# A change to a kernel

A Trainium2 kernel in raw Bass. Each change is traced through the code before it is run; then its result is given, and at the end why.

## The inputs

From the reference program:

~~~python
kernel_name = 'mk_decoder_preln_d2_seqx_r4_00baa5'
~~~

The reference program's inputs, by name, type and shape:

~~~text
x: float32 [2, 1024, 256]
ctx_768: float32 [2, 154, 192]
L0_attn_w_q: float32 [16, 16]
L0_attn_b_q: float32 [16, 16]
L0_attn_phi_q: float32 [16, 16]
L0_attn_w_k: float32 [16, 16]
L0_attn_b_k: float32 [16, 16]
L0_attn_phi_k: float32 [16, 16]
L0_attn_w_v: float32 [16, 16]
L0_attn_b_v: float32 [16, 16]
L0_attn_w_out: float32 [256]
L0_attn_b_out: float32 [256]
L0_xattn_ln1_g: float32 [256]
L0_xattn_ln1_b: float32 [256]
L0_xattn_ln2_g: float32 [192]
L0_xattn_ln2_b: float32 [192]
L0_xattn_Wq: float32 [256, 256]
L0_xattn_bq: float32 [256]
L0_xattn_Wk: float32 [192, 256]
L0_xattn_bk: float32 [256]
L0_xattn_Wv: float32 [192, 256]
L0_xattn_bv: float32 [256]
L0_xattn_Wo: float32 [256, 256]
L0_xattn_bo: float32 [256]
L0_ffn_gate_weight: float32 [8, 256]
L0_ffn_e_score_correction_bias: float32 [8]
L0_ffn_gate_proj: float32 [8, 128, 256]
L0_ffn_up_proj: float32 [8, 128, 256]
L0_ffn_down_proj: float32 [8, 256, 128]
L1_attn_q_w: float32 [256, 256]
L1_attn_q_b: float32 [256]
L1_attn_k_w: float32 [256, 256]
L1_attn_k_b: float32 [256]
L1_attn_v_w: float32 [256, 512]
L1_attn_v_b: float32 [512]
L1_attn_g_w: float32 [256, 512]
L1_attn_g_b: float32 [512]
L1_attn_o_w: float32 [512, 256]
L1_attn_o_b: float32 [256]
L1_xattn_Wq: float32 [256, 512]
L1_xattn_Wk: float32 [192, 512]
L1_xattn_Wv: float32 [192, 512]
L1_xattn_Wo: float32 [512, 256]
L1_xattn_bo: float32 [256]
L1_ffn_k0: bool [512, 1024]
L1_ffn_k1: bool [1024, 1024]
L1_ffn_k2: bool [1024, 256]
L1_ffn_s0: float32 []
L1_ffn_s1: float32 []
L1_ffn_s2: float32 []
~~~

## The kernel

This version passes the check below. Parts that the changes do not touch are left out, as marked.

~~~python
from contextlib import ExitStack
import itertools
import math
import numpy as np
import concourse.bass as bass
from concourse import mybir
from concourse.alu_op_type import AluOpType as ALU
ACT = mybir.ActivationFunctionType
F32 = mybir.dt.float32
F16 = mybir.dt.float16
BF16 = mybir.dt.bfloat16
U8 = mybir.dt.uint8
U32 = mybir.dt.uint32
AX_X = mybir.AxisListType.X
P = 128
B, S, D = 2, 1024, 256
NT = B * S // P
# ... lines 18 to 43 left out
        self.eng, self.sem, self.base, self.seen = eng, sem, 0, 0
# ... lines 45 to 51 left out
        self.before = self.base + self.seen
# ... lines 53 to 56 left out
def wait(eng, sem, n):
    if not (isinstance(n, int) and n <= 0):
        eng.wait_ge(sem, n)
QUADS, SLOTS, EXPS = 8, 9, 12
RING = 24
ROOT2 = math.sqrt(2.0)
QUADS, SLOTS, EXPS = 8, 9, 12
RING = 24
ROOT2 = math.sqrt(2.0)
QUADS, SLOTS, EXPS = 8, 9, 12
RING = 24
ROOT2 = math.sqrt(2.0)
PER_RADIAN = TABLE / (2 * math.pi)
QUADS, SLOTS, EXPS = 8, 9, 12
RING = 24
ROOT2 = math.sqrt(2.0)
PER_RADIAN = TABLE / (2 * math.pi)
QUADS, SLOTS, EXPS = 8, 9, 12
RING = 24
ROOT2 = math.sqrt(2.0)
PER_RADIAN = TABLE / (2 * math.pi)
def table_attention(nc, x, ins, early):
    with ExitStack() as ctx:
        sb = lambda n, s, d=F32: ctx.enter_context(nc.sbuf_tensor(f"t_{n}", s, d))
        signals = ctx.enter_context(Signals(nc))
        sem = lambda n: signals.new(f"t_{n}")
        ps = lambda n, s, d=F32: ctx.enter_context(nc.psum_tensor(f"t_{n}", s, d))
        ident = sb("ident", [P, P])
# ... lines 85 to 93 left out
        pT = sb("pT", [P, RING, 512])
# ... lines 95 to 129 left out
        GROUPS = QUADS // 2
# ... lines 131 to 217 left out
        def _(v):
# ... lines 219 to 226 left out
            def variances(b):
# ... lines 228 to 230 left out
                s0, s1, s2, s3 = (sm[:, k, tiles] for k in range(4))
# ... lines 232 to 235 left out
                v.scalar_tensor_tensor(s3, s1, 1.0 / D, s0, ALU.mult, ALU.add).then_inc(var_ready, 1)
# ... lines 237 to 243 left out
            def normalise(t0, t1, done):
                for t in range(t0, t1):
                    v.tensor_scalar(xn[:, t], x[:, t, :], sm[:, 2, t:t + 1], sm[:, 4, t:t + 1],
                                    ALU.subtract, ALU.mult).then_inc(done, 1)
# ... lines 248 to 328 left out
            def copy_o(g, j):
                v.wait_ge(weighed, SLOTS * g + LAST_SLOT[j] + 1)
# ... lines 331 to 346 left out
            def pre_o(n):
                t0, tiles, c0, wide = place_of(n)
# ... lines 349 to 356 left out
            def post_o(n):
                t0, tiles, c0, wide = place_of(n)
# ... lines 359 to 455 left out
        def _(a):
# ... lines 457 to 493 left out
            def copy_o(g, j):
                a.wait_ge(weighed, SLOTS * g + LAST_SLOT[j] + 1)
                if g:
                    a.wait_ge(ot_turned, 2 * (g - 1) + j + 1)
                a.copy(oT[:, j, :], ot[j][:]).then_inc(ot_copied, 1)
# ... lines 499 to 507 left out
            for h in range(2):
# ... lines 509 to 514 left out
                for c, (w, parts) in enumerate(((cosines, cos_parts), (sines, sin_parts))):
                    a.wait_ge(formed, 2 * h + 1 + c)
                    a.copy(parts[:, :, 0, 512 * h:512 * h + 512], piece(w)).then_inc(rounded, 1)
# ... lines 518 to 634 left out
CTX, CK = 154, 192
# ... lines 636 to 639 left out
class Rows:
    RING = 4
    def __init__(self, nc, ctx, signals, name, x, room):
        sb = lambda n, s, d=F32: ctx.enter_context(nc.sbuf_tensor(f"{name}_{n}", s, d))
        sem = lambda n: signals.new(f"{name}_{n}")
# ... lines 645 to 696 left out
    def high(self, a, n):
        if n % 2 == 0:
            a.wait_ge(self.nm_ready, n // 2 + 1)
        for t in (2 * n, 2 * n + 1):
            wait(a, self.turned, t - self.RING + 1)
            a.activation(self.xh[:, t % self.RING, 0, :], self.x[:, t, :], ACT.Identity, bias=self.sm[:, 0, t:t + 1], scale=self.sm[:, 3, t:t + 1]).then_inc(self.xh_ready, 1)
    def low(self, v, own, n):
# ... lines 704 to 706 left out
        for t in (2 * n, 2 * n + 1):
            v.wait_ge(own.sem, own.base + own.seen - 1 + t % 2)
            v.wait_ge(self.xh_ready, t + 1)
            wait(v, self.turned, t - self.RING + 1)
            v.tensor_tensor(self.xh[:, t % self.RING, 1, :], self.xn[:, t % 2, :], self.xh[:, t % self.RING, 0, :], ALU.subtract).then_inc(self.xn_ready, 1)
# ... lines 712 to 717 left out
    def copy(self, a, t, d):
        a.wait_ge(self.turned, t + 1)
        a.copy(self.tile(t), d.rearrange("p (c k) -> p c k", c=4)).then_inc(self.xT_ready, 1)
QSCALE = (512 // 8) ** -0.5 / WGAIN
class Opening:
    SPANS, FIRST = ((0, 4), (4, 10), (10, NT)), 2
    def __init__(self, signals, x, room):
        sem = lambda n: signals.new(f"op_{n}")
# ... lines 726 to 729 left out
        self.ident = room[:, 1280:1280 + P]
        self.qT = room[:, 1408:2432].rearrange("p (t c k) -> p t c k", t=2, c=4)
# ... lines 732 to 762 left out
    def normalise(self, a, t):
        a.wait_ge(self.nm_ready, 1 + sum(t >= n for n, _ in self.SPANS[1:]))
        wait(a, self.x_turned, t - 1)
        a.activation(self.xn[:, t % 2, :], self.x[:, t, :], ACT.Identity, bias=self.sm[:, 0, t:t + 1], scale=self.sm[:, 3, t:t + 1]).then_inc(self.normed, 1)
# ... lines 767 to 774 left out
    def high(self, a, t, ps):
        a.wait_ge(self.x_turned, t + 1)
        a.copy(self.xT[:, t % 2, 0:2, :], ps[:, 0:D].rearrange("p (c k) -> p c k", c=2)).then_inc(self.x_high, 1)
# ... lines 778 to 780 left out
    def project(self, t_, t, keys, psq):
        if t >= self.FIRST:
            t_.wait_ge(self.q_copied, t)
        t_.wait_ge(self.x_split, t + 1)
        for ec in range(4):
            for c in range(2):
                for px, pw in ((0, 0), (0, 1), (1, 0)):
                    last = t_.matmul(psq[:, P * ec:P * ec + P], keys.wq16[:, pw, c, P * ec:P * ec + P], self.xT[:, t % 2, 2 * px + c, :],
                                     start=(ec + c + px + pw == 0), stop=(c + px == 2), skip_group_check=True)
        last.then_inc(self.q_ready, 1)
    def copy_q(self, a, t, psq):
        a.wait_ge(self.q_ready, t + 1)
        a.mul(self.qT[:, t % 2].rearrange("p c k -> p (c k)"), psq[:], QSCALE).then_inc(self.q_copied, 1)
class Early:
    def __init__(self, nc, ctx, signals):
        sb = lambda n, s, d=F32: ctx.enter_context(nc.sbuf_tensor(f"ce_{n}", s, d))
# ... lines 797 to 822 left out
class Keys:
    NH, SLOTS = 8, 10
# ... lines 825 to 829 left out
        sb = lambda n, s, d=F32: ctx.enter_context(nc.sbuf_tensor(f"ck_{n}", s, d))
        sem = lambda n: signals.new(f"ck_{n}")
        self.kT = sb("kT", [P, 4, B * CTX])
# ... lines 833 to 852 left out
        self.ident = ahead.ident
        self.cT, self.ps = cT, psum
# ... lines 855 to 902 left out
        ps = self.ps[:, i % 2, :]
# ... lines 904 to 920 left out
    def step_high(self, a, i):
        kind, c = self.STEPS[i]
        a.wait_ge(self.prod, i + 1)
        if kind == "k":
            a.mul(self.kT[:, c, :], self.ps[:, i % 2, 0:B * CTX], 1.0 / WGAIN).then_inc(self.k_used, 1)
# ... lines 926 to 934 left out
    def step_product(self, t_, i):
        mm = t_.matmul
        kind, c = self.STEPS[i]
        ps = self.ps[:, i % 2, :]
# ... lines 939 to 971 left out
def single_attention(nc, x, ins, lent, keys, ahead, early, routes):
    SCALE = E1 ** -0.5
    PAIRS, RINGS = NT // 2, 4
    SPANS = ((0, 4), (4, 10), (10, NT))
    CHUNKS = ((0, P), (P, P), (2 * P, B * CTX - 2 * P))
    LO = Keys.LO_ROW
    THREE = ((0, 0), (0, 1), (1, 0))
    with ExitStack() as ctx:
        sb = lambda n, s, d=F32: ctx.enter_context(nc.sbuf_tensor(f"c0_{n}", s, d))
        signals = ctx.enter_context(Signals(nc))
        sem = lambda n: signals.new(f"c0_{n}")
        ps = lambda n, s, d=F32: ctx.enter_context(nc.psum_tensor(f"c0_{n}", s, d))
# ... lines 984 to 998 left out
        mx, rec = sb("mx", [P, 2, 2]), sb("rec", [P, 2, 2, 2])
        pn = sb("pn", [P, 2, 2, 2, P])
        pT = sb("pT", [P, 2, 2, 4, P], F16)
# ... lines 1002 to 1004 left out
        psx, pss, pst, pso, extra = ps("psx", [P, 512]), ps("pss", [P, 2, 512]), ps("pst", [P, 512]), ps("pso", [P, 512]), ps("extra", [P, 512])
        keys.borrow(ahead, early.cT, ps("keys", [P, 2, 512]))
        ident = keys.ident
# ... lines 1008 to 1018 left out
        scored, max_ready, exp_done, rec_ready, p_turned, p_high, p_split = (
            sem(n) for n in ("scored", "max_ready", "exp_done", "rec_ready", "p_turned", "p_high", "p_split"))
        out_ready, x_done = sem("out_ready"), sem("x_done")
# ... lines 1022 to 1030 left out
        A_BANK = [pst[:, 0:B * CTX], pso[:, 0:B * CTX]]
        VO_BANK = extra[:]
        def inside(p):
            return 0 <= p < PAIRS
        def two(a):
            return a.rearrange("p (b k) -> p b k", b=B)
        def tokens(k):
            c0, n = CHUNKS[k]
            return (pss[0:n, 0, 0:CK], extra[0:n, 0:CK], pss[0:n, 1, 0:CK])[k], n
        def back(c):
            return pst[:, 0:B * CTX] if c == 0 else pso[0:CK - P, 0:B * CTX]
# ... lines 1042 to 1056 left out
        def _(g):
# ... lines 1058 to 1073 left out
            g.memset(pn[:, :, :, 1, :], 0.0).then_inc(made, 1)
# ... lines 1075 to 1087 left out
        def _(v):
# ... lines 1089 to 1129 left out
            def x_low(p):
                if inside(p):
                    v.wait_ge(x_high, p + 1)
                    v.tensor_tensor(xT[:, p % RINGS, 2:4, :], psx[:].rearrange("p (c k) -> p c k", c=2), xT[:, p % RINGS, 0:2, :], ALU.subtract).then_inc(x_split, 1)
            def maxima(p):
                if inside(p):
                    v.wait_ge(scored, p + 1)
                    wait(v, exp_done, p - 1)
                    v.tensor_reduce(mx[:, p % 2, :], two(pss[:, p % 2, 0:2 * CTX]), AX_X, ALU.max, negate=True).then_inc(max_ready, 1)
            def shares(p):
                if inside(p):
                    q = p % 2
                    v.wait_ge(exp_done, p + 1)
                    wait(v, x_done, p - 1)
                    L(v.tensor_scalar(rec[:, q, 0], pn[:, q, :, 1, REST], XSCALE, None, ALU.mult))
                    v.reciprocal(rec[:, q, 1], rec[:, q, 0]).then_inc(rec_ready, 1)
            def p_low(p):
                if inside(p):
                    q = p % 2
                    v.wait_ge(p_high, p + 1)
                    v.tensor_tensor(pT[:, q, 1].rearrange("p s k -> p (s k)"), pst[:], pT[:, q, 0].rearrange("p s k -> p (s k)"), ALU.subtract).then_inc(p_split, 1)
            def add(p):
                if inside(p):
                    v.wait_ge(out_ready, p + 1)
                    v.wait_ge(rec_ready, p + 1)
                    for i in range(2):
                        t = 2 * p + i
                        last = v.scalar_tensor_tensor(x[:, t, :], pso[:, D * i:D * i + D], rec[:, p % 2, 1, i:i + 1], x[:, t, :], ALU.mult, ALU.add)
                    last.then_inc(x_done, 1)
            def woven(s):
                if s in WEIGH_OUT:
                    vo_low(WEIGH_OUT.index(s))
# ... lines 1162 to 1189 left out
            x_low(0)
# ... lines 1191 to 1204 left out
            v.scalar_tensor_tensor(row[r], extra[r, 0:B * CTX], SCALE, row_high[r], ALU.mult, ALU.subtract).then_inc(row_ready, 1)
            offsets(1)
            x_low(1)
            keys.low_of(v, 2)
            keys.low_of(v, 3)
            for s in STEPS:
# ... lines 1211 to 1213 left out
                p_low(s - 1)
                maxima(s + 1)
                if s >= 0:
                    x_low(s + 2)
# ... lines 1218 to 1243 left out
        def _(a):
# ... lines 1245 to 1247 left out
            def normalise(p):
                if inside(p):
                    a.wait_ge(nm_ready, 1 + sum(2 * p >= t0 for t0, _ in SPANS[1:]))
                    wait(a, x_turned, p - 1)
                    for t in (2 * p, 2 * p + 1):
                        a.activation(xn[:, t % 4, :], x[:, t, :], ACT.Identity, bias=sm[:, 0, t:t + 1], scale=sm[:, 3, t:t + 1]).then_inc(normed, 1)
            def high_x(p):
                if inside(p):
                    a.wait_ge(x_turned, p + 1)
                    wait(a, scored, p - RINGS + 1)
                    a.copy(xT[:, p % RINGS, 0:2, :], psx[:].rearrange("p (c k) -> p c k", c=2)).then_inc(x_high, 1)
# ... lines 1259 to 1264 left out
            def exps(p):
                if inside(p):
                    q = p % 2
                    a.wait_ge(max_ready, p + 1)
                    a.wait_ge(made, 6)
                    wait(a, p_turned, p - 1)
                    wait(a, rec_ready, p - 1)
                    for i in range(2):
                        flat = pn[:, q, i].rearrange("p s k -> p (s k)")
                        last = a.activation(flat[:, 0:CTX], pss[:, q, CTX * i:CTX * i + CTX], ACT.Exp, bias=mx[:, q, i:i + 1], scale=1.0, accum_out=flat[:, CTX:CTX + 1])
                    last.then_inc(exp_done, 1)
            def high_p(p):
                if inside(p):
                    a.wait_ge(p_turned, p + 1)
                    wait(a, out_ready, p - 1)
                    a.copy(pT[:, p % 2, 0].rearrange("p s k -> p (s k)"), pst[:]).then_inc(p_high, 1)
            def woven(s):
                if s in WEIGH_OUT:
                    b = WEIGH_OUT.index(s)
# ... lines 1284 to 1290 left out
            normalise(0)
# ... lines 1292 to 1296 left out
            normalise(1)
# ... lines 1298 to 1305 left out
            a.copy(c16[:, 0, 0, :], full[:, 0, :]).then_inc(c_high, 1)
# ... lines 1307 to 1319 left out
            a.mul(row_high[r], extra[r, 0:B * CTX], SCALE).then_inc(row_hi, 1)
            a.mul(row[0:1], extra[0:1, 0:B * CTX], SCALE).then_inc(row_hi, 1)
            high_x(1)
            normalise(2)
# ... lines 1324 to 1326 left out
            for s in STEPS:
                woven(s)
                exps(s + 1)
# ... lines 1330 to 1332 left out
                high_p(s)
                high_x(s + 3)
                normalise(s + 4)
# ... lines 1336 to 1346 left out
                if s in (7, 8):
                    for t in (2 * s - 14, 2 * s - 13):
                        routes.copy(a, t, TURNED[t % 2])
# ... lines 1350 to 1352 left out
        def _(t_):
            mm = t_.matmul
            def parted(d, pairs):
                todo = [(l[:, pl], r[:, pr]) for l, r in pairs for pl, pr in THREE]
                for n, (l, r) in enumerate(todo):
                    last = mm(d, l, r, start=(n == 0), stop=(n == len(todo) - 1))
                return last
            def turn_x(p):
                if inside(p):
                    t_.wait_ge(normed, 2 * p + 2)
                    wait(t_, x_split, p)
                    for c in range(2):
                        for i in range(2):
                            last = t_.transpose(psx[:, 2 * P * c + P * i:2 * P * c + P * i + P], xn[:, (2 * p + i) % 4, P * c:P * c + P], ident[:])
                    last.then_inc(x_turned, 1)
            def project(n):
                w = wk16 if n < 2 else wv16
                c = n % 2
                if n == 0:
                    t_.wait_ge(c_split, 2)
                    t_.wait_ge(in_split, 4)
                    t_.wait_ge(c_mid, 1)
                    t_.wait_ge(c_ends, 2)
                if n >= 2:
                    t_.wait_ge(in_split, 4)
                    t_.wait_ge(a_split, n - 1)
                parted(KV_BANK[n], [(w[0:r, :, ch, P * c:P * c + P], c16[0:r, :, ch, :]) for ch, r in ((0, P), (1, CK - P))]).then_inc(kv_made, 1)
            def score(p):
                if inside(p):
                    b, q, r = p // (PAIRS // B), p % 2, p % RINGS
                    t_.wait_ge(x_split, p + 1)
                    wait(t_, exp_done, p - 1)
                    for i in range(2):
                        d = pss[:, q, CTX * i:CTX * i + CTX]
                        for c in range(2):
                            for px, pw in THREE:
                                mm(d, xT[:, r, 2 * px + c, P * i:P * i + P], A[:, pw, c, b, :], start=(i + c + px + pw == 0), stop=False, skip_group_check=True)
                        last = mm(d, one16[:], row[:, CTX * b:CTX * b + CTX], start=False, stop=True, skip_group_check=True)
                    last.then_inc(scored, 1)
            def turn_p(p):
                if inside(p):
                    t_.wait_ge(exp_done, p + 1)
                    wait(t_, p_split, p)
                    if p == 0:
                        t_.wait_ge(kv_split, 3)
                    for k in range(4):
                        last = t_.transpose(pst[:, P * k:P * k + P], pn[:, p % 2, k // 2, k % 2, :], ident[:])
                    last.then_inc(p_turned, 1)
            def output(p):
                if inside(p):
                    b, q = p // (PAIRS // B), p % 2
                    t_.wait_ge(p_split, p + 1)
# ... lines 1405 to 1407 left out
                    for i in range(2):
                        for k in range(2):
                            for pa, pw in THREE:
                                last = mm(pso[:, D * i:D * i + D], pT[:, q, pa, 2 * i + k, :], VO[:, pw, b, k, :],
                                          start=(i + k + pa + pw == 0), stop=(k + pa == 2), skip_group_check=True)
                    last.then_inc(out_ready, 1)
            def woven(s):
                if s in WEIGH_OUT:
                    weigh_out(WEIGH_OUT.index(s))
                for i in WOVEN.get(s, ()):
                    keys.step_product(t_, i)
            def weigh_out(b):
# ... lines 1420 to 1428 left out
                for n, (ec, (pv, pw)) in enumerate((ec, pp) for ec in range(2) for pp in THREE):
                    mm(d[:, 0:D], v16[:, pv, ec, CTX * b:CTX * b + P], wo16[:, pw, ec, :], start=(n == 0), stop=(n == 5), skip_group_check=True)
                mm(d[:, D:2 * D], keys.pick, bo16[:], start=False, stop=False, skip_group_check=True)
                for n, (ec, (pv, pw)) in enumerate((ec, pp) for ec in range(2) for pp in THREE):
                    last = mm(d[0:REST, D:2 * D], v16[:, pv, ec, CTX * b + P:CTX * b + CTX], wo16[:, pw, ec, :], start=False, stop=(n == 5), skip_group_check=True)
# ... lines 1434 to 1436 left out
            for k, (c0, n) in enumerate(CHUNKS):
                d, _ = tokens(k)
                t_.transpose(d[:, 0:P], early.cT[:, 0, c0:c0 + n], ident[:])
                last = t_.transpose(d[:, P:CK], early.cT[0:CK - P, 1, c0:c0 + n], ident[0:CK - P, 0:CK - P])
                if k:
                    last.then_inc(c_turned, 1)
            turn_x(0)
            t_.wait_ge(c_mid, 1)
            t_.wait_ge(c_ends, 2)
            for c, r in ((0, P), (1, CK - P)):
                for k, (c0, n) in enumerate(CHUNKS):
                    last = t_.transpose(back(c)[:, c0:c0 + n], cn[0:n, k, P * c:P * c + r], ident[0:n, 0:n])
# ... lines 1449 to 1452 left out
            for ec in range(2):
                for dc in range(2):
                    last = mm(extra[:, 500 + ec:501 + ec], wq[:, dc, P * ec:P * ec + P], early.gain[:, dc, 1:2], start=(ec + dc == 0), stop=(dc == 1), skip_group_check=True)
            last.then_inc(qb_made, 1)
            project(0)
            project(1)
            turn_x(1)
            t_.wait_ge(kv_split, 2)
            t_.wait_ge(in_split, 5)
            for c in range(2):
                parted(A_BANK[c], [(wqT16[:, :, ec, P * c:P * c + P], k16[:, :, ec, :]) for ec in range(2)]).then_inc(a_made, 1)
            t_.wait_ge(qb_ready, 1)
            for ec in range(2):
                last = mm(extra[0:LO + 1, 0:B * CTX], qb[:, ec, :], kfull[:, ec, :], start=(ec == 0), stop=(ec == 1))
# ... lines 1467 to 1470 left out
            for s in STEPS:
                score(s + 1)
                output(s - 2)
                if s == -1:
                    project(2)
                    project(3)
                woven(s)
                turn_p(s)
                turn_x(s + 3)
                if s == 7:
                    t_.wait_ge(lent.made, 5)
                    t_.wait_ge(vo_split, 2)
                    t_.wait_ge(x_split, PAIRS)
                if s in (7, 8):
                    for t in (2 * s - 14, 2 * s - 13):
                        routes.turn(t_, t, TURNED[t % 2], lent.id16, t - 1)
                if s == 9:
                    routes.logit(t_, 0, psl)
def headed_attention(nc, x, ins, keys, signs, rows, opening):
    NH, SLOTS = Keys.NH, Keys.SLOTS
# ... lines 1491 to 1497 stand in the diff
        sem = lambda n: signals.new(f"c1_{n}")
        ps = lambda n, s, d=F32: ctx.enter_context(nc.psum_tensor(f"c1_{n}", s, d))
        x_split = opening.x_split
# ... lines 1501 to 1514 stand in the diff
        STEPS = range(-1, NT + 4)
        def inside(t):
# ... lines 1517 to 1526 stand in the diff
            def weigh_rest(t):
# ... lines 1528 to 1534 stand in the diff
            own.link(g.memset(pn[:, :, NH, Keys.ONE_AT:Keys.ONE_AT + 1], 1.0))
            signs.identity(g, own)
            for s in STEPS:
                weigh_rest(s - 1)
                if s == 2:
                    opening.power(g, 2)
                signs.on_gpsimd(g, own, s)
                if s == 1:
                    rows.constants(g)
                if s in (10, 14):
                    rows.power(g, (s - 10) // 4)
        @block.vector
        def _(v):
            own = Tally(v, s_v)
            L = own.link
            def x_low(t):
                if inside(t) and t >= opening.FIRST:
                    opening.low(v, t, psx)
            def maxima(t, j):
                if inside(t):
                    if j == 0:
                        wait(v, exp_done, 3 * (t - 1))
                        v.wait_ge(two_scored, t + 1)
                    else:
# ... lines 1559 to 1565 stand in the diff
                    v.wait_ge(exp_done, 3 * (t + 1))
# ... lines 1567 to 1594 stand in the diff
                if s == 2:
                    opening.statistics(v, own, 2)
                    opening.spread(v, own, 2)
                if s == 4:
                    opening.offsets(v, 2)
                if s in (7, 8):
                    v.wait_ge(x_done, 2 * s - 12)
                    rows.statistics(v, own, 2 * s - 14, 2 * s - 12)
                if s == 9:
                    rows.spread(v, own, 0)
                if s == 11:
                    rows.offsets(v, 0)
                if s in (12, 13):
                    rows.low(v, own, s - 12)
                if s in (10, 11):
                    v.wait_ge(x_done, 2 * s - 14)
# ... lines 1611 to 1618 left out
        def _(a):
            def normalise(t):
                if inside(t) and t >= opening.FIRST + 2:
                    opening.normalise(a, t)
            def high_x(t):
                if inside(t) and t >= opening.FIRST:
                    a.wait_ge(q_ready, t - 1)
                    opening.high(a, t, psx)
            def copy_q(t):
                if inside(t) and t >= opening.FIRST:
                    wait(a, scored, 2 * (t - 1))
                    wait(a, two_scored, t - 1)
                    opening.copy_q(a, t, psq)
            def exps(t, j):
                if inside(t):
                    q, k = t % 2, FIRST[j]
                    a.wait_ge(max_ready, 3 * t + j + 1)
                    if j == 0:
# ... lines 1637 to 1663 stand in the diff
                if s in (16, 17):
                    rows.high(a, s - 14)
                for t in TURN_AT.get(s, ()):
                    rows.copy(a, t, ROW_BANKS[t % 2])
        @block.tensor
        def _(t_):
            mm = t_.matmul
            three = ((0, 0), (0, 1), (1, 0))
            def turn_x(t):
                if inside(t) and t >= opening.FIRST:
                    opening.turn(t_, t, psx)
            def project(t):
                if inside(t) and t >= opening.FIRST:
                    opening.project(t_, t, keys, psq)
            def score(t):
                if inside(t):
# ... lines 1680 to 1726 stand in the diff
                    if t % 2:
                        t_.wait_ge(q_copied, NT)
                    rows.turn(t_, t, ROW_BANKS[t % 2], signs.id16, t - 1)
NE = 8
WSCALE = 64.0
NBLK, BT = 4, 512
class Lent:
    def __init__(self, nc, ctx, signals):
        sb = lambda n, s, d=F32: ctx.enter_context(nc.sbuf_tensor(f"gw_{n}", s, d))
        self.raw = sb("raw", [P, 3, 2048])
        self.parts = [sb(n, [P, 2, 2048], F16) for n in ("gate", "up", "down")]
        self.landed = [signals.new(f"gw_landed{j}") for j in range(3)]
        self.high_done, self.low_done = signals.new("gw_high_done"), signals.new("gw_low_done")
        self.id16 = sb("id16", [P, P], F16)
        self.limit, self.after = sb("limit", [P, NE]), sb("after", [P, NE, NE])
        self.cwT, self.pick = sb("cwT", [P, B * S], F16), sb("pick", [P, NE, P], F16)
# ... lines 1743 to 1777 left out
class Routes(Rows):
    def __init__(self, nc, ctx, signals, x, room):
        super().__init__(nc, ctx, signals, "mr", x, room)
        sb = lambda n, s, d=F32: ctx.enter_context(nc.sbuf_tensor(f"mr_{n}", s, d))
        sem = lambda n: signals.new(f"mr_{n}")
# ... lines 1783 to 1785 left out
        self.s, self.sc = sb("s", [P, NT, NE]), sb("sc", [P, TPB, NE])
        self.grp, self.cnt4, self.cnt8, self.den = sb("grp", [P, TPB, 4]), sb("cnt4", [P, TPB, 4]), sb("cnt8", [P, TPB, NE]), sb("den", [P, TPB])
        self.gt, self.below = sb("gt", [P, TPB, NE, NE]), sb("below", [P, TPB, NE])
        self.cw16 = sb("cw16", [P, NT, 2, NE], F16)
# ... lines 1790 to 1807 left out
    def copy_weights(self, a, b, psw, lent):
        a.wait_ge(self.cw_turned, b + 1)
        a.copy(lent.cwT[0:2 * NE, BT * b:BT * b + BT], psw).then_inc(self.cwT_ready, 1)
# ... lines 1811 to 1826 left out
    def among(self, v, own, vals, n, top, lent):
        TPB, L = BT // P, own.link
        other = vals.unsqueeze(2).broadcast_to((P, TPB, n, n))
        this = vals.unsqueeze(3).broadcast_to((P, TPB, n, n))
# ... lines 1831 to 1833 left out
        own.mark(v.tensor_reduce(top, above, AX_X, ALU.add))
        L(v.tensor_reduce(below, above.rearrange("p t i j -> p t j i"), AX_X, ALU.add))
# ... lines 1836 to 1847 left out
    def choice(self, v, own, b, lent):
# ... lines 1849 to 1852 left out
        L(v.tensor_reduce(den[:], s, AX_X, ALU.add))
# ... lines 1854 to 1858 left out
def experts(nc, x, ins, lent, ahead, routes):
    with ExitStack() as ctx:
        sb = lambda n, s, d=F32: ctx.enter_context(nc.sbuf_tensor(f"m_{n}", s, d))
        signals = ctx.enter_context(Signals(nc))
        sem = lambda n: signals.new(f"m_{n}")
        ps = lambda n, s, d=F32: ctx.enter_context(nc.psum_tensor(f"m_{n}", s, d))
# ... lines 1865 to 1877 left out
        psx = shared.bitcast(F16)[:, 512:1024]
# ... lines 1879 to 1902 left out
        def _(v):
# ... lines 1904 to 1928 left out
            for n in range(NBLK * NE):
# ... lines 1930 to 1935 left out
                if b + 1 < NBLK:
# ... lines 1937 to 1940 left out
                    if e in TILES_AT:
                        routes.low(v, own, 2 * (b + 1) + TILES_AT.index(e))
# ... lines 1943 to 1950 left out
        def _(a):
# ... lines 1952 to 1958 left out
            def high(n):
# ... lines 1960 to 1962 left out
                a.copy(hp[:, n % 3, 0, :], h[:, n % 2, :]).then_inc(hi_done, 1)
            gate(0)
            routes.copy_weights(a, 0, psw, lent)
            for n in range(1, NBLK * NE):
# ... lines 1967 to 1969 left out
                if b + 1 < NBLK:
                    t = TPB * (b + 1)
                    if e == TILES_AT[0]:
                        routes.high(a, 2 * b + 2)
                        routes.copy(a, t, psx)
                    if e == TILES_AT[1]:
                        routes.high(a, 2 * b + 3)
                        routes.copy(a, t + 1, psx)
                        routes.copy(a, t + 2, psx)
                    if e == LOGITS_AT:
                        routes.copy(a, t + 3, psx)
# ... lines 1981 to 1986 left out
        def _(t_):
            mm = t_.matmul
            t_.wait_ge(lent.made, 5)
            def gate_up(n):
                b, e, k = n // NE, n % NE, n % 2
                for w, d, s in ((gw, psg[:, k, :], g_ready), (uw, psu[:, k, :], u_ready)):
                    if n >= 2:
                        t_.wait_ge(silu_done if w is gw else h_ready, n - 1)
                    for c in range(2):
                        for px, pw in ((0, 0), (0, 1), (1, 0)):
                            last = mm(d, w[:, pw, 1024 * c + P * e:1024 * c + P * e + P], routes.block(b)[:, 2 * px + c, :],
# ... lines 1998 to 2006 left out
                mm(psc[:, 0, :], pick[:, e, :], cwT[:, BT * b:BT * b + BT], start=True, stop=True).then_inc(u_ready, 1)
            def project(n):
                b, e, k = n // NE, n % NE, n % 3
                t_.wait_ge(parts_done, n + 1)
                if n == 0:
                    t_.wait_ge(lent.low_done, 6)
                if e == 0 and b:
                    t_.wait_ge(added, b)
                for j in range(4):
                    for ph_, pw in ((0, 0), (0, 1), (1, 0)):
                        last = mm(acc[:, j, :], hp[:, k, ph_, P * j:P * j + P], dw[:, pw, D * e:D * e + D],
                                  start=(e == 0 and j % 2 == 0 and ph_ + pw == 0), stop=(e == NE - 1 and ph_ == 1), skip_group_check=True)
                last.then_inc(down, 1)
# ... lines 2020 to 2022 left out
            for n in range(2, NBLK * NE + 2):
# ... lines 2024 to 2027 left out
                if b + 1 < NBLK:
                    if e == TILES_AT[1]:
                        routes.turn(t_, t + 1, psx, id16, t + 1)
                    if e == LOGITS_AT:
                        routes.turn(t_, t + 3, psx, id16, t + 3)
                project(n - 2)
                if b + 1 < NBLK:
                    if e in TILES_AT:
                        routes.turn(t_, t + 2 * TILES_AT.index(e), psx, id16, t + 2 * TILES_AT.index(e))
# ... lines 2037 to 2040 left out
                if (b, e) == (NBLK - 1, 0):
                    t_.wait_ge(routes.xT_ready, NT)
# ... lines 2043 to 2045 left out
VC = VD + 1
# ... lines 2047 to 2068 left out
class Ahead:
    SPANS = ((0, 4), (4, 12), (12, NT))
    NB = 1536 + D
    LO_ROW = 32
    def __init__(self, nc, ctx, signals, x):
        sb = lambda n, s, d=F32: ctx.enter_context(nc.sbuf_tensor(f"ra_{n}", s, d))
        sem = lambda n: signals.new(f"ra_{n}")
        self.x = x
        self.st, self.sm = sb("st", [P, NT, 6]), sb("sm", [P, 5, NT])
        self.xn = sb("xn", [P, 2, D])
        self.xT = sb("xT", [P, 4, B * S], F16)
        self.ident = sb("ident", [P, P])
# ... lines 2081 to 2100 left out
        self.last = room[:, 4096:4096 + 1536]
# ... lines 2102 to 2118 left out
    def constants(self, g, own):
# ... lines 2120 to 2123 left out
        own.link(g.memset(self.ident[:], 0.0))
        g.affine_select(out=self.ident[:], in_=self.ident[:], compare_op=ALU.not_equal, fill=1.0, base=0,
# ... lines 2126 to 2166 left out
    def turn(self, t_, t, ps):
        t_.wait_ge(self.normed, t + 1)
        wait(t_, self.ready, t)
        for c in range(2):
            last = t_.transpose(ps[:, P * c:P * c + P], self.xn[:, t % 2, P * c:P * c + P], self.ident[:])
        last.then_inc(self.turned, 1)
    def high(self, a, t, ps):
        a.wait_ge(self.turned, t + 1)
        a.copy(self.xT[:, 0:2, P * t:P * t + P], ps[:, 0:2 * P].rearrange("p (c k) -> p c k", c=2)).then_inc(self.high_done, 1)
# ... lines 2176 to 2179 left out
    def turn_two(self, t_, t, ps):
        t_.wait_ge(self.normed, t + 2)
        wait(t_, self.ready, t)
        for i in range(2):
            for c in range(2):
                to = P * (2 * i + c)
                last = t_.transpose(ps[:, to:to + P], self.xn[:, i, P * c:P * c + P], self.ident[:])
# ... lines 2187 to 2189 left out
    def high_two(self, a, t, ps):
        a.wait_ge(self.turned, t + 2)
        a.copy(self.two(0, t), ps.rearrange("p (i c k) -> p i c k", i=2, c=2)).then_inc(self.high_done, 2)
# ... lines 2193 to 2215 left out
    def rotated_high_first(self, a, ps):
        parts, heads = self.parts_first(ps)
        a.wait_ge(self.rot_done, 1)
        a.copy(parts[:, :, :, 0:KD], heads).then_inc(self.rot_high, 1)
# ... lines 2220 to 2312 left out
def retention(nc, x, ins, ahead, opening, keys):
    with ExitStack() as ctx:
        sb = lambda n, s, d=F32: ctx.enter_context(nc.sbuf_tensor(f"r_{n}", s, d))
        signals = ctx.enter_context(Signals(nc))
        sem = lambda n: signals.new(f"r_{n}")
        ps = lambda n, s, d=F32: ctx.enter_context(nc.psum_tensor(f"r_{n}", s, d))
        psq, psv = ps("psq", [P, 512]), ps("psv", [P, 512])
        ptr = ps("ptr", [P, 512])
        pss = ps("pss", [P, 2, 512])
        pso = ps("pso", [P, 2, 512])
# ... lines 2323 to 2350 left out
        def inside(t):
            return 0 <= t < NT
        def turned_parts(t):
            return rot[:, t % ROTS] if t else ahead.rot0
        def upto(eng, s, n):
            if n > 0:
                eng.wait_ge(s, min(n, NT))
        STEPS = range(-2, NT + 3)
        FIRST = 4
# ... lines 2360 to 2417 left out
        def _(v):
# ... lines 2419 to 2433 left out
            def x_low(t):
                if inside(t) and t >= FIRST:
                    ahead.low(v, t, psq)
# ... lines 2437 to 2449 left out
            def centre(t):
                if inside(t):
# ... lines 2452 to 2457 left out
                    v.tensor_reduce(sm[:, q, 1, :], sq[:], AX_X, ALU.add).then_inc(sq_used, 1)
            def rotate(t):
                if inside(t) and t:
# ... lines 2461 to 2471 left out
                    v.tensor_tensor(psq[:], psq[:], rb[:], ALU.add).then_inc(rot_done, 1)
# ... lines 2473 to 2524 left out
        def _(a):
            def squares(t):
                if inside(t):
# ... lines 2528 to 2531 left out
                    a.copy(cen[:, q].rearrange("p (a h) d -> p a h d", a=2), heads[:, :, :, 0:VD]).then_inc(cen_done, 1)
                    wait(a, sq_used, t)
                    a.activation(sq[:].rearrange("p (a h) d -> p a h d", a=2), heads, ACT.Square, scale=VD ** -0.5).then_inc(sq_done, 1)
            def high(t, j):
                if inside(t):
# ... lines 2537 to 2539 left out
                    a.copy(att[:, t % 2, 0, 2 * j:2 * j + 2].rearrange("p h g m -> p (h g m)"), pss[:].rearrange("p j m -> p (j m)")).then_inc(hi_done, 1)
            def copy_turned(t, n, turned, done):
                if inside(t):
# ... lines 2543 to 2546 left out
                    a.copy(qkT[:, t % 2, which].rearrange("p a g m -> p (a g m)"), ptr16[:, 0:wide]).then_inc(done, 1)
            def rotated_high(t):
                if inside(t) and t:
# ... lines 2550 to 2552 left out
                    a.copy(turned_parts(t)[:, 0:2, :, 0:KD], psq[:].rearrange("p (a h d) -> p a h d", a=2, h=HR)).then_inc(rot_high, 1)
# ... lines 2554 to 2569 left out
            def z_high(t):
                if inside(t):
                    a.wait_ge(z_turned, t + 1)
                    wait(a, o_ready, t - 1)
                    a.copy(zT[:, t % 2, 0].rearrange("p c m -> p (c m)"), ptr[:]).then_inc(zhi_done, 1)
# ... lines 2575 to 2610 left out
        def _(t_):
            mm = t_.matmul
            t_.wait_ge(ahead.made, 3)
            def score(t, half):
                if inside(t):
                    q = t % 2
                    if half == 0:
                        t_.wait_ge(k_copied, t + 1)
                        wait(t_, lo_done, 2 * t)
                    else:
                        t_.wait_ge(lo_done, 2 * t + 1)
                    for g in range(4):
                        for j in range(2):
                            h = 2 * half + j
                            r = slice(32 * h, 32 * h + 32)
                            mm(pss[:, j, P * g:P * g + P], qkT[r, q, 1, g, :], qkT[r, q, 0, g, :], start=(g == 0), stop=False, skip_group_check=True)
                        for j in range(2):
                            h = 2 * half + j
                            r = slice(32 * h, 32 * h + 32)
                            last = mm(pss[:, j, P * g:P * g + P], qkT[r, q, 2, g, :], qkT[r, q, 0, g, :], start=False, stop=True, skip_group_check=True)
                    last.then_inc(scored, 1)
            def weigh(t):
                if inside(t):
# ... lines 2634 to 2640 left out
                    for g in range(4):
                        bank, c0 = g // 2, 4 * VC * (g % 2)
# ... lines 2643 to 2651 left out
            def project(t, d, c0, done):
                todo = [(xT[:, 2 * px + c, P * t:P * t + P], w16[:, pw, c, c0:c0 + 512]) for c in range(2) for px, pw in ((0, 0), (0, 1), (1, 0))]
                for i, (l, r) in enumerate(todo):
                    last = mm(d, l, r, start=(i == 0), stop=(i == len(todo) - 1))
                last.then_inc(done, 1)
# ... lines 2657 to 2708 left out
            def turn_x(t):
                if inside(t) and t >= FIRST:
                    t_.wait_ge(rot_low, t - 1)
                    ahead.turn(t_, t, psq)
# ... lines 2713 to 2725 left out
            for s in STEPS:
# ... lines 2727 to 2742 left out
                if s == NT:
                    t_.wait_ge(rot_low, NT)
                    t_.wait_ge(lo_done, 2 * NT)
# ... lines 2746 to 2753 left out
        sb = lambda n, s, d=F32: ctx.enter_context(nc.sbuf_tensor(f"fs_{n}", s, d))
        sem = lambda n: signals.new(f"fs_{n}")
# ... lines 2756 to 2804 left out
        to, left, right, op = todo[n]
# ... lines 2806 to 2815 left out
def signed_ffn(nc, x, ins, out, signs, rows, keys, room):
    with ExitStack() as ctx:
        sb = lambda n, s, d=F32: ctx.enter_context(nc.sbuf_tensor(f"f_{n}", s, d))
        signals = ctx.enter_context(Signals(nc))
        sem = lambda n: signals.new(f"f_{n}")
        ps = lambda n, s, d=F32: ctx.enter_context(nc.psum_tensor(f"f_{n}", s, d))
# ... lines 2822 to 2840 left out
        acc, psx = ps("acc", [P, 2, D]), ps("psx", [P, 2, 512], F16)
# ... lines 2842 to 2850 left out
        CHUNKS = (0, 4, 1, 5, 2, 6, 3, 7)
# ... lines 2852 to 2857 left out
        def raw_parts(b, i):
            n, bank = CHUNKS[i], tile_bank(b, i)
# ... lines 2860 to 2900 left out
        def _(v):
# ... lines 2902 to 2940 left out
            def add(b, j, bank):
                for t in (TPB * b + j, TPB * b + j + 1):
                    v.wait_ge(summed, TPB * b + j + 2)
                    v.scalar_tensor_tensor(x[:, t, :], bank[:, t % 2, :], signs.sign[:, 5:6], x[:, t, :], ALU.mult, ALU.add).then_inc(added, 1)
# ... lines 2945 to 3005 left out
        def _(a):
# ... lines 3007 to 3015 left out
            def token_high(b, i, j):
# ... lines 3017 to 3022 left out
                a.copy(tm[:, b % 2, 0, i, j], hf[i][j]).then_inc(t_high, 1)
# ... lines 3024 to 3027 left out
            def keep(u, done, into, freed, kept):
                a.wait_ge(done, u + 1)
                wait(a, freed, u - 1)
                a.copy(into[u % 2], halves(z[u % 2])).then_inc(kept, 1)
# ... lines 3032 to 3099 left out
        def _(t_):
            mm = t_.matmul
            def tile(b, i):
                n, bank = CHUNKS[i], tile_bank(b, i)
# ... lines 3104 to 3168 left out
            def sums(b, j, bank):
                if j % 2 == 0:
                    wait(t_, added, TPB * b + (j if bank is acc else 0))
# ... lines 3172 to 3261 left out
def laid_out(a):
    flat = lambda n, *axes: np.ascontiguousarray(a[n].transpose(*axes))
# ... lines 3264 to 3274 left out
    for to, n in (("gateT", "gate_proj"), ("upT", "up_proj"), ("downT", "down_proj")):
# ... lines 3276 to 3291 left out
~~~

## The check

Each version is built for the chip and then run in the instruction-level simulator with its race detector on. The run must end, and the outputs must be finite and agree with the reference within bounds. A version can fail by a data race, a semaphore race, a deadlock, NaN or inf, wrong values, a read of memory that it has not written, or a refusal by the build. The simulator fills memory that was never written with NaN and refuses most reads of bytes that still belong to an earlier tile. The race detector takes semaphore waits and drains, with what follows from them, as order. Queue order serves between TensorE's matmuls and transposes, except in the row-tile case below; on another engine it does not order a compute instruction's write after an earlier compute instruction's read, whatever the distance. It also counts as data races, when nothing orders them, two engines on one PSUM bank and 32-partition quadrant, reads included; two matmuls from different row tiles of one tiling mode into one bank and quadrant; and two Pool instructions in which different Q7 cores both read or both write the same 16 partitions, the cores being counted from each operand's start partition. A wait on an engine's compute instruction covers its earlier compute instructions. Most reads of SBUF or PSUM bytes last written under another tensor's name are refused, padding included.

## Change 1, to the kernel above

~~~diff
--- before.py
+++ after.py
@@ -1491,7 +1491,8 @@
     BANKS = ((0, 2, 4), (1, 3, 5), (6, 7))
     ORDER = (6, 1, 0, 3, 2, 7, 4, 5)
     FIRST = (2, 0, 1)
-    GROUPS = ((1, 4, 8), (0, 0, 4), (0, 8, 10))
+    RING, LAST = 5, NT - 1
+    GROUPS = ((3, 4, 8), (4, 0, 4), (0, 8, 10))
     with ExitStack() as ctx:
         sb = lambda n, s, d=F32: ctx.enter_context(nc.sbuf_tensor(f"c1_{n}", s, d))
         signals = ctx.enter_context(Signals(nc))
@@ -1501,14 +1502,15 @@
         qT, q_ready, q_copied = opening.qT, opening.q_ready, opening.q_copied
         mx, tot = sb("mx", [P, 2, 9]), sb("tot", [P, 2, 2, NH])
         pt, pn = sb("pt", [P, 2, NH, CTX]), sb("pn", [P, 2, SLOTS, P])
-        pT = sb("pT", [P, 2, 2, SLOTS, P], F16)
+        ph, pT = sb("ph", [P, 2, 2, SLOTS, P], F16), sb("pT", [P, 2, 2, SLOTS, P], F16)
         ident = opening.ident
-        psx, psq, pss, pst, pso = ps("psx", [P, 512]), ps("psq", [P, 512]), ps("pss", [P, 3, 512]), ps("pst", [P, 2, 512]), ps("pso", [P, 512])
+        psx, psq, pss, pso = ps("psx", [P, 512]), ps("psq", [P, 512]), ps("pss", [P, RING, 512]), ps("pso", [P, 512])
         s_v, s_g = sem("s_v"), sem("s_g")
         max_ready, exp_done = sem("max_ready"), sem("exp_done")
         six_scored, two_scored, scored = sem("six_scored"), sem("two_scored"), sem("scored")
         total_ready, main_weighed, rest_weighed, p_turned, p_high, p_split = (
             sem(n) for n in ("total_ready", "main_weighed", "rest_weighed", "p_turned", "p_high", "p_split"))
+        parted_high, parted, p_landed = sem("parted_high"), sem("parted"), sem("p_landed")
         out_ready, x_done = sem("out_ready"), sem("x_done")
         TURN_AT = {NT - 2: (0,), NT - 1: (1, 2), NT: (3,)}
         ROW_BANKS = (psx.bitcast(F16)[:, 512:1024], psq.bitcast(F16)[:, 0:512])
@@ -1517,10 +1519,16 @@
             return 0 <= t < NT
         def flat(a):
             return a.rearrange("p s k -> p (s k)")
+        def bank(t, k):
+            return (3 * t + FIRST.index(k)) % RING
         block = ctx.enter_context(nc.Block())
         @block.sync
         def _(sp):
             signs.load(sp, ins)
+            for t in range(LAST):
+                sp.wait_ge(parted, t + 1)
+                wait(sp, out_ready, t - 1)
+                sp.dma_start(pT[:, t % 2].rearrange("p a s k -> p (a s) k"), ph[:, t % 2].rearrange("p a s k -> p (a s k)"), transpose=True).then_inc(p_landed, 16)
         @block.gpsimd
         def _(g):
             own = Tally(g, s_g)
@@ -1528,7 +1536,7 @@
                 if inside(t):
                     q = t % 2
                     g.wait_ge(total_ready, t + 1)
-                    wait(g, p_turned, 3 * (t - 1))
+                    wait(g, parted, t - 1)
                     rest = pn[:, q, NH:SLOTS, :].rearrange("p g (h k) -> p (g h) k", k=32)[:, :, 0:REST]
                     g.tensor_tensor(rest, pt[:, q, :, P:CTX], tot[:, q, 1, :].unsqueeze(2).broadcast_to((P, NH, REST)), ALU.mult).then_inc(rest_weighed, 1)
             own.link(g.memset(pn[:, :, NH:SLOTS, :], 0.0))
@@ -1559,7 +1567,7 @@
                         v.wait_ge(scored, 2 * t + 2)
                     k = FIRST[j]
                     n = len(BANKS[k])
-                    v.tensor_reduce(mx[:, t % 2, 3 * k:3 * k + n], pss[:, k, 0:n * CTX].rearrange("p (h k) -> p h k", k=CTX), AX_X, ALU.max, negate=True).then_inc(max_ready, 1)
+                    v.tensor_reduce(mx[:, t % 2, 3 * k:3 * k + n], pss[:, bank(t, k), 0:n * CTX].rearrange("p (h k) -> p h k", k=CTX), AX_X, ALU.max, negate=True).then_inc(max_ready, 1)
             def weigh(t):
                 if inside(t):
                     q = t % 2
@@ -1567,28 +1575,32 @@
                     wait(v, rest_weighed, t - 1)
                     v.reciprocal(tot[:, q, 1, :], tot[:, q, 0, :]).then_inc(total_ready, 1)
                     v.wait_ge(total_ready, t + 1)
-                    wait(v, p_turned, 3 * (t - 1))
+                    wait(v, parted, t - 1)
                     v.tensor_tensor(pn[:, q, 0:NH, :], pt[:, q, :, 0:P], tot[:, q, 1, :].unsqueeze(2).broadcast_to((P, NH, P)), ALU.mult).then_inc(main_weighed, 1)
+            def part_low(t):
+                if inside(t) and t < LAST:
+                    q = t % 2
+                    v.wait_ge(parted_high, t + 1)
+                    v.tensor_tensor(flat(ph[:, q, 1]), flat(pn[:, q]), flat(ph[:, q, 0]), ALU.subtract).then_inc(parted, 1)
             def p_low(t, j):
-                if inside(t):
-                    q = t % 2
-                    bank, a, b = GROUPS[j]
-                    v.wait_ge(p_high, 3 * t + j + 1)
-                    v.tensor_tensor(flat(pT[:, q, 1, a:b, :]), pst[:, bank, 0:P * (b - a)], flat(pT[:, q, 0, a:b, :]), ALU.subtract).then_inc(p_split, 1)
+                if t == LAST:
+                    b, s0, s1 = GROUPS[j]
+                    v.wait_ge(p_high, j + 1)
+                    v.tensor_tensor(flat(pT[:, t % 2, 1, s0:s1, :]), pss[:, b, 0:P * (s1 - s0)], flat(pT[:, t % 2, 0, s0:s1, :]), ALU.subtract).then_inc(p_split, 1)
             def add(t):
                 if inside(t):
                     v.wait_ge(out_ready, t + 1)
                     v.scalar_tensor_tensor(x[:, t, :], pso[:, 0:D], 1.0 / XSCALE, x[:, t, :], ALU.mult, ALU.add).then_inc(x_done, 1)
             for s in STEPS:
-                x_low(s + 1)
-                p_low(s - 2, 1)
+                maxima(s, 0)
                 weigh(s - 1)
+                for j in range(3):
+                    p_low(s - 1, j)
+                maxima(s, 1)
+                maxima(s, 2)
+                x_low(s + 2)
+                part_low(s - 1)
                 add(s - 3)
-                p_low(s - 2, 2)
-                maxima(s, 0)
-                maxima(s, 1)
-                p_low(s - 1, 0)
-                maxima(s, 2)
                 if s == 0:
                     signs.scales(v)
                 signs.on_vector(v, s - 1)
@@ -1637,27 +1649,33 @@
                         wait(a, main_weighed, t - 1)
                         wait(a, rest_weighed, t - 1)
                     for n, h in enumerate(BANKS[k]):
-                        last = a.activation(pt[:, q, h, :], pss[:, k, n * CTX:n * CTX + CTX], ACT.Exp,
+                        last = a.activation(pt[:, q, h, :], pss[:, bank(t, k), n * CTX:n * CTX + CTX], ACT.Exp,
                                             bias=mx[:, q, 3 * k + n:3 * k + n + 1], scale=1.0, accum_out=tot[:, q, 0, h:h + 1])
                     last.then_inc(exp_done, 1)
+            def part_high(t):
+                if inside(t) and t < LAST:
+                    q = t % 2
+                    a.wait_ge(main_weighed, t + 1)
+                    a.wait_ge(rest_weighed, t + 1)
+                    wait(a, p_landed, 16 * (t - 1))
+                    a.copy(flat(ph[:, q, 0]), flat(pn[:, q])).then_inc(parted_high, 1)
             def high_p(t, j):
-                if inside(t):
-                    q = t % 2
-                    bank, b0, b1 = GROUPS[j]
-                    a.wait_ge(p_turned, 3 * t + j + 1)
+                if t == LAST:
+                    b, s0, s1 = GROUPS[j]
+                    a.wait_ge(p_turned, j + 1)
                     if j == 0:
                         wait(a, out_ready, t - 1)
-                    a.copy(flat(pT[:, q, 0, b0:b1, :]), pst[:, bank, 0:P * (b1 - b0)]).then_inc(p_high, 1)
+                    a.copy(flat(pT[:, t % 2, 0, s0:s1, :]), pss[:, b, 0:P * (s1 - s0)]).then_inc(p_high, 1)
             for s in STEPS:
+                exps(s, 0)
                 high_x(s + 2)
-                high_p(s - 2, 2)
-                normalise(s + 4)
-                high_p(s - 1, 0)
-                exps(s, 0)
-                high_p(s - 1, 1)
+                part_high(s - 1)
+                for j in range(3):
+                    high_p(s - 1, j)
                 exps(s, 1)
                 exps(s, 2)
-                copy_q(s + 1)
+                normalise(s + 4)
+                copy_q(s + 2)
                 signs.on_scalar(a, s)
                 if s in (11, 12):
                     rows.high(a, s - 11)
@@ -1680,47 +1698,45 @@
                     b, q = t // TB, t % 2
                     t_.wait_ge(q_copied, t + 1)
                     for n, h in enumerate(ORDER):
-                        if n == 0:
-                            wait(t_, exp_done, 3 * t)
+                        k, c0 = next((k, CTX * hs.index(h)) for k, hs in enumerate(BANKS) if h in hs)
+                        if n < 3:
+                            wait(t_, exp_done, 3 * t + FIRST.index(k) - RING + 1)
                         if h == 7:
                             t_.wait_ge(six_scored, t + 1)
-                        k, c0 = next((k, CTX * hs.index(h)) for k, hs in enumerate(BANKS) if h in hs)
                         r = slice(64 * (h % 2), 64 * (h % 2) + 64)
-                        last = mm(pss[:, k, c0:c0 + CTX], qT[r, q, h // 2, :], keys.kT[r, h // 2, CTX * b:CTX * b + CTX],
+                        last = mm(pss[:, bank(t, k), c0:c0 + CTX], qT[r, q, h // 2, :], keys.kT[r, h // 2, CTX * b:CTX * b + CTX],
                                   start=(c0 == 0), stop=True, skip_group_check=True)
                         if h in (4, 5, 6, 7):
                             last.then_inc({6: six_scored, 7: two_scored}.get(h, scored), 1)
             def turn_p(t, j):
-                if inside(t):
-                    bank, a, b = GROUPS[j]
+                if t == LAST:
+                    b, s0, s1 = GROUPS[j]
                     if j == 0:
                         t_.wait_ge(main_weighed, t + 1)
-                        wait(t_, p_split, 3 * (t - 1) + 1 if t else 0)
-                    if j == 1:
-                        wait(t_, p_split, 3 * t)
                     if j == 2:
                         t_.wait_ge(rest_weighed, t + 1)
-                        t_.wait_ge(p_split, 3 * t + 2)
-                    for k in range(a, b):
-                        last = t_.transpose(pst[:, bank, P * (k - a):P * (k - a) + P], pn[:, t % 2, k, :], ident)
+                    for k in range(s0, s1):
+                        last = t_.transpose(pss[:, b, P * (k - s0):P * (k - s0) + P], pn[:, t % 2, k, :], ident)
                     last.then_inc(p_turned, 1)
             def output(t):
                 if inside(t):
                     b, q = t // TB, t % 2
-                    t_.wait_ge(p_split, 3 * (t + 1))
+                    if t < LAST:
+                        t_.wait_ge(p_landed, 16 * (t + 1))
+                    else:
+                        t_.wait_ge(p_split, 3)
                     wait(t_, x_done, t)
                     todo = [(pT[:, q, pa, k, :], keys.VO[:, pw, b, k, :]) for k in range(SLOTS) for pa, pw in three]
                     for n, (l, r) in enumerate(todo):
                         last = mm(pso[:, 0:D], l, r, start=(n == 0), stop=(n == len(todo) - 1))
                     last.then_inc(out_ready, 1)
             for s in STEPS:
-                turn_p(s - 1, 0)
-                turn_p(s - 1, 1)
-                project(s + 1)
+                score(s + 1)
+                project(s + 2)
+                turn_x(s + 3)
+                for j in range(3):
+                    turn_p(s - 1, j)
                 output(s - 2)
-                turn_x(s + 3)
-                turn_p(s - 1, 2)
-                score(s + 1)
                 for t in TURN_AT.get(s, ()):
                     t_.wait_ge(signs.made, 1)
                     t_.wait_ge(x_split, NT)
~~~

### Trace

1. Hunks in diff order.
 - Constants: `RING, LAST = 5, NT - 1`; `GROUPS` now names banks 3, 4, 0 of `pss`.
 - Tiles: fp16 `ph` is added, `pst` is dropped and `pss` grows from 3 to 5 banks. New semaphores are `parted_high`, `parted`, `p_landed`.
 - `bank(t, k)` rotates score banks. The sync engine issues one transposing DMA per tile from `ph` to `pT`, 0..14, each adding 16 to `p_landed`.
 - GpSimd `weigh_rest` waits on `parted` in place of `p_turned`.
 - VectorE: `maxima` uses `bank`; `weigh` waits on `parted`; `part_low` is new; `p_low` serves only `LAST`; the step order changes.
 - ScalarE: `exps` uses `bank`; `part_high` is new; `high_p` serves only `LAST`; the step order changes.
 - TensorE: `score` has a new bank wait; `turn_p` serves only `LAST`; `output` waits on `p_landed`; the step order changes.

2. Space and legality. PSUM holds `psx` 1, `psq` 1, `pss` 5, `pso` 1: 8 banks, as 1+1+3+2+1 before. `ph` is 2·2·10·128·2 = 10240 bytes per partition; the SBUF total cannot be formed from the printed lines. The DMA source is [128, 2560] fp16 and the destination [128, 20, 128]. The issuer is SP, the dtype has two bytes, and 128 partitions is a multiple of 16. These meet the transpose constraints in the Trainium skill's DMA page.

3. Does score bank reuse overwrite live scores? `FIRST.index` gives k=2 position 0, k=0 position 1, k=1 position 2. Use u = 3t+pos sits in bank u mod 5. Tile 0 takes 0, 1, 2; tile 1 takes 3, 4, 0; tile 7 takes 1, 2, 3; tile 15 takes 0, 1, 2. The prior use of a bank is u−5, and its exp is complete at `exp_done` u−4. The wait is `3 * t + FIRST.index(k) - RING + 1` = u−4. The first three heads are 6, 1, 0, hence positions 0, 2, 1, one per bank, each waiting before its first write. The maxima read precedes exp through `max_ready`. Heads 6 and 7 lie on different row tiles in one bank, and `t_.wait_ge(six_scored, t + 1)` separates them. Closed.

4. Does the reordered pipeline deadlock? At s=-1 TensorE does `score(0)` and `turn_x(2)`. At s=0 it does `score(1)`, `project(2)`, `turn_x(3)`. `project(2)` wants `x_split` 3, from VectorE `x_low(2)` at s=0, after ScalarE `high_x(2)` at s=0; that needs `turn_x(2)`, already issued. `copy_q(2)` at s=0 wants `scored` 2 and `two_scored` 1, from `score(0)`. At s=7 `score(8)` wants `exp_done` 20, 22 and 21 at its three bank waits; 22 is `exps(7,0)`, first in ScalarE step 7, fed by `maxima(7,0)` and `score(7)` of TensorE step 6. `output(5)` wants `x_done` 5, from `add(4)` at VectorE step 7, whose `out_ready` 5 came from TensorE step 6. The new chain at s=7 is `weigh(6)`, `part_high(6)`, `part_low(6)`, DMA 6, and then `output(6)` in step 8. No cycle appears.

5. Is `pn` overwritten while read? Both writers for tile t wait `parted` t−1, which `part_low(t-2)` supplies. That instruction waits `parted_high`, so the ScalarE read is covered too. At t=15 the need is 14, and tiles through 13 supply it. The low subtraction reads GpSimd's slots 8 and 9; `parted_high` follows ScalarE's `rest_weighed` wait, and the pad memset is earlier on GpSimd. Closed by that chain.

6. The last tile. `turn_p(15, j)` writes banks 3, 4, 0. Banks 3 and 4 held uses 43 and 44, bank 0 held use 45. `main_weighed` 16 follows all 48 exps, so all three are free. `high_p(15, 0)` wants `out_ready` 14, meaning `output(13)`, the last reader of `pT` slot 1; that output's wait for DMA 13 is on `p_landed`, whose count step 7 takes up. `output(15)` waits `p_split` 3. The row transposes into `psx` wait `x_split` 16, and those into `psq` wait `q_copied` 16. Apart from that count, these endings hold.

7. How is `p_landed` counted? DMA t increments it by 16. `output(t)` waits `16 * (t + 1)`; `part_high(t)` waits `16 * (t - 1)`. If DMAs landed in turn, 16(t−1) would cover DMAs 0..t−2 and free `ph` slot t%2. Question: can a later DMA be in flight during such a wait?

8. Trace DMA 4 and DMA 5. DMA 5 needs `parted` 6 and `out_ready` 4.
 - `parted` 6 is `part_low(5)`, after `part_high(5)`, which waits `p_landed` 64: DMAs 0..3.
 - `part_high(5)` also wants `main_weighed` 6 and `rest_weighed` 6, which follow `exps(5, ·)` and `score(5)`. On GpSimd and VectorE the `parted` wait is 4.
 - `out_ready` 4 is `output(3)`, which waits `p_landed` 64.
 - `output(4)`, the waiter on 80, is in TensorE step 6. VectorE's `part_low(5)` is in step 6 before `add(3)`, and ScalarE's `part_high(5)` in step 6 waits on nothing that follows `output(4)`.
 No line makes SP wait for DMA 4 before issuing DMA 5. Both may be outstanding on one semaphore.

9. Consequence. `output(4)` waits for 80. With 64 counted, DMA 4 may have given 12 of its 16 and DMA 5 the other 4. The Trainium skill's DMA page states that the engines finish independently, that completion is not FIFO per issuing engine, and that two DMAs in flight sharing one semaphore let a wait pass before the earlier has landed. The wait on 80 can therefore be met by different increments. The same pair meets `part_high(6)`, which also waits 80 before overwriting `ph` slot 0, DMA 4's source. The first such pair is DMAs 0 and 1: DMA 1 waits `parted` 2 and no `out_ready`, while `output(0)` waits 16.

10. Could slot ordering close this? The slot guards link DMA t with DMA t−2 only; adjacent DMAs use opposite slots and nothing orders them. SP has only `parted` and `out_ready` waits between issues. `signs.load` is not printed and stands before the loop, so it adds no wait between these DMAs.

11. Weighing. The score ring, `pn` reuse, step order and last-tile path all close. The open fault is the single counter `p_landed` under two unordered transposing DMAs, with exact waits at 16(t+1) and 16(t−1). It exists from the first two tiles. A data race on `pT` or `ph` is its shadow, but the wait is the ambiguous object. Forecast: a semaphore race on `p_landed`. The remaining doubt is whether DMAs of one SP queue are credited as ordered by the detector, in which case nothing else found would stop it.

Verdict before the run: it fails with a semaphore race (chance of passing: 35 in 100).

### Result

The version failed with a semaphore race.

~~~text
SemaphoreRace: SP (I-12200) increments semaphore 163:c1_p_landed from 16 to 32 and is not ordered after PE (I-13353)'s wait for it >= 16, which can be met by SP (I-12198) (incremented it to 16) and also by this update: on hardware the wait may pass after either.
~~~

## Trying a fix

Steps 7 to 10 found this fault. The message is their first pair: SP I-12198 is DMA 0, I-12200 is DMA 1, adding 16 to 32, and PE I-13353 is `output(0)` waiting for 16. A repair must order each increment after the earlier DMA's full count; one SP wait serves `output` and `part_high` alike.

~~~diff
--- before.py
+++ after.py
@@ -1529,4 +1529,5 @@
                 sp.wait_ge(parted, t + 1)
                 wait(sp, out_ready, t - 1)
+                wait(sp, p_landed, 16 * t)
                 sp.dma_start(pT[:, t % 2].rearrange("p a s k -> p (a s) k"), ph[:, t % 2].rearrange("p a s k -> p (a s k)"), transpose=True).then_inc(p_landed, 16)
         @block.gpsimd
~~~

DMA t now starts only once DMAs 0 to t-1 have given 16·t, so its increment follows everything that a wait for 16·t counted, on TensorE or ScalarE. The new wait needs only DMAs already issued, so it adds no cycle, and it takes no space or semaphore. SP reached DMA 1, so `signs.load` does not block. What remains is a fault hidden behind the first, in left-out waits or in the values that the transpose writes. Chance of passing: 84 in 100.

The patched version passed the check.

The run confirms, in the simulator, that the wait on SP removes the race and hides no second fault; the patched version was not run on a chip. It cures the fault for both waiters, `output` and `part_high`, but adds more order than needed: adjacent DMAs use opposite slots, yet DMA t can no longer be in flight with DMA t-1. That overlap is given up. The try's sentence that a repair must order each increment after the earlier DMA's full count is too strict. One semaphore per slot would also do, as `part_high(t)` already waits for DMA t-2 before DMA t can be issued. An increment ordered after the wait itself is safe too.

## Why change 1 failed

The deciding rule is in the Trainium skill's DMA page: with two DMAs in flight on one semaphore, early engine completions of the second can fill the first's count. Before the change no DMA stood here: TensorE transposed into `pst`, and each of `p_turned`, `p_high` and `p_split` was raised by one compute engine, one step per instruction. A chip could be harmed too, as `output` may read stale `pT` and `part_high` may overwrite `ph` still being read (not run).

The trace in hindsight. The forecast of a semaphore race was right. Steps 8 and 9 decided it, and step 9 named the very first pair. The result settles step 11's doubt: the detector does not credit one SP queue with ordering two DMA increments. The second waiter named, `part_high(6)` on 80, appears in no message; in the patched version DMA 5 is issued only at 80, so that wait can be met only by DMAs 0 to 4. Step 10 touched the left-out body of `signs.load`, but it runs before the loop, and the message shows SP past it. The pass also bears out, for the simulator, the checks of score ring, `pn` reuse, step order and last tile.

To carry over. When a change adds a DMA per tile that counts on one semaphore, check whether the next DMA's issue depends on the previous one having landed. Slot guards that reach back two tiles can leave adjacent DMAs in flight together. One semaphore per slot keeps that overlap, provided each slot's next DMA is issued only after its previous one has landed. With one shared semaphore, each increment that a wait does not count must be ordered after that wait or after the increments that it counts; a wait for the earlier landing before each issue does this and gives the overlap up.
